# A change to a kernel

A Trainium2 kernel in Tile. Each change is traced through the code before it is run; then its result is given, and at the end why.

## The inputs

From the reference program:

~~~python
kernel_name = 'mk_gnn_preln_d1_gnn_r8_57709c'
_drawn_inputs = setup_inputs
def setup_inputs(seed: int=0):
    np.random.seed(seed)
    _w = jnp.asarray
    def _rec_inputs():
        import jax
        import jax.numpy as jnp
        _gk = jax.random.key(seed)
        x = -0.0003713 + 1 * jax.random.normal(jax.random.fold_in(_gk, 1), (12500, 128), jnp.float32)
        src = jax.random.randint(jax.random.fold_in(_gk, 2), (200000,), 0, 12500, jnp.int32)
        dst = jax.random.randint(jax.random.fold_in(_gk, 3), (200000,), 0, 12500, jnp.int32)
        _o = jnp.argsort(dst, stable=True)
        src = src[_o]
        dst = dst[_o]
        return (x, src, dst)
    x, src, dst = _rec_inputs()
    def _L0_gnn_setup():
        import jax, jax.numpy as jnp
        import numpy as np
        N, E, D, H = (12500, 75000, 128, 512)
        key = jax.random.key(seed)
        ks = jax.random.split(key, 9)
        s = 0.05
        return {'z': jax.random.normal(ks[0], (N, D), dtype=jnp.float32), 'edge_index': jax.random.randint(ks[1], (2, E), 0, N, dtype=jnp.int64), 'Wg': jax.random.normal(ks[2], (D, D), dtype=jnp.float32) * s, 'Ws': jax.random.normal(ks[3], (D, D), dtype=jnp.float32) * s, 'bg': jnp.zeros((D,), dtype=jnp.float32), 'W1': jax.random.normal(ks[4], (D, H), dtype=jnp.float32) * s, 'b1': jnp.zeros((H,), dtype=jnp.float32), 'W2': jax.random.normal(ks[5], (H, H), dtype=jnp.float32) * s, 'b2': jnp.zeros((H,), dtype=jnp.float32), 'W3': jax.random.normal(ks[6], (H, D), dtype=jnp.float32) * s, 'b3': jnp.zeros((D,), dtype=jnp.float32)}
    _L0_gnn_all = _L0_gnn_setup()
    _L0_gnn_in = {k: v for k, v in _L0_gnn_all.items() if k in ('Wg', 'Ws', 'bg', 'W1', 'b1', 'W2', 'b2', 'W3', 'b3')}
    del _L0_gnn_all
    return {'x': x, 'src': src, 'dst': dst, 'L0_gnn_Wg': _L0_gnn_in['Wg'], 'L0_gnn_Ws': _L0_gnn_in['Ws'], 'L0_gnn_bg': _L0_gnn_in['bg'], 'L0_gnn_W1': _L0_gnn_in['W1'], 'L0_gnn_b1': _L0_gnn_in['b1'], 'L0_gnn_W2': _L0_gnn_in['W2'], 'L0_gnn_b2': _L0_gnn_in['b2'], 'L0_gnn_W3': _L0_gnn_in['W3'], 'L0_gnn_b3': _L0_gnn_in['b3']}
def setup_inputs(seed=0):
    import zlib
    import numpy as np
    out = dict(_drawn_inputs(seed))
    spreads = {'L0_gnn_bg': (0.0, 0.1),
     'L0_gnn_b1': (0.0, 0.1),
     'L0_gnn_b2': (0.0, 0.1),
     'L0_gnn_b3': (0.0, 0.1)}
    factors = {}
    for name, (base, spread) in spreads.items():
        noise = np.random.default_rng([zlib.crc32(name.encode()), seed]).standard_normal(out[name].shape)
        drawn = base * np.exp(spread * noise) if base else spread * noise
        out[name] = jnp.asarray(drawn.astype(out[name].dtype))
    for name, factor in factors.items():
        out[name] = (out[name] * factor).astype(out[name].dtype)
    return out
~~~

## The kernel

This version passes the check below. Parts that the changes do not touch are left out, as marked.

~~~python
from contextlib import ExitStack
import concourse.bass as bass
import concourse.tile as tile
from concourse import mybir
from concourse._compat import with_exitstack
F32 = mybir.dt.float32
BF16 = mybir.dt.bfloat16
I32 = mybir.dt.int32
U8 = mybir.dt.uint8
AF = mybir.ActivationFunctionType
ALU = mybir.AluOpType
AX = mybir.AxisListType
PSUM = bass.MemoryType.PSUM
P = 128
EPS = 1e-5
CPR = 16
BLK = 512
PIECE = 10
GRP = 8
NRAW = 10
RAW0 = 256
STEP = 112
AHEAD = 26
LATE, SOON = 28, 14
LEAD = 24
QUICK = 1312
SPREAD = 8
BEHIND = 2
EVERY = 4
AT = 3
SHARES = 75, 90
FROM, ENDS = 30, (1480, 1540)
MARGIN = 28
SUMS_AT, BANK = 1 << 25, 2048
AHEAD_OF_USE = 2
EDGE_BANK = 7
TOGETHER = 4
LOADS = 16
TAB_AT = 17728
WINDOWS = ((0, 144), (1496, 88), (1536, 56), (1552, 40))
W_RAW = 160
W = 24
W_MAX = max(W_RAW, *(w for _, w in WINDOWS))
TILE_EVERY = 14
PAST = 255
MAY_BE_OFF = 240
SEEN = 656
TOLD = 14
EARLY, WINDOW_BUFS = 5, 6
NCOPY = 4
GPIECE = 16
GAHEAD = 3
def windowed(ctx, tc, x, src, dst, Wg, Ws, bg, W1, b1, W2, b2, W3, b3, out, flag):
    nc = tc.nc
    N, D = x.shape
    (E,) = src.shape
    H = W1.shape[1]
    HM = H // P
    NT = -(-N // P)
    NP = NT * P
    ROW = CPR * P
    NROW = -(-E // ROW)
    FULL = E // ROW
    REST = E - FULL * ROW
    NCH = -(-E // P)
    LAST = E - (NCH - 1) * P
    NCOL = NROW * CPR
# ... lines 68 to 71 left out
    def raw(c):
        return RAW0 <= c < RAW1 and (c - RAW0) % STEP < GRP
    def first(w, span=per):
        return (span - w) // 2
    def window(c):
        if raw(c):
            return per * (c - c % GRP) + first(W_RAW, per * GRP), W_RAW
        w = [w for c0, w in WINDOWS if c0 <= c][-1]
        return per * c + first(w), w
    each = E // N
    spans = [(first(W_RAW, per * GRP) - per * GRP, W_RAW + per * GRP), *((first(w) - per, w + per) for _, w in WINDOWS)]
# ... lines 83 to 90 left out
    lanes = ([], [])
    slots = [c for c in range(AT, NCH, EVERY) if FROM <= c < max(ENDS) and not raw(c)]
    within = [sum(c < end for c in slots) for end in ENDS]
    owed = [0.5] * 3
    for c in slots:
        shares = [n / k * (c < end) for n, k, end in zip(SHARES, within, ENDS)]
        owed = [o + n for o, n in zip(owed, [*shares, 1 - sum(shares)])]
        kind = max(range(3), key=lambda k: owed[k])
# ... lines 99 to 101 left out
    apart = sum(lanes, [])
    blocks, n = [], 0
    for w in [BLK] * (N // BLK - 1) + [BLK // 2] + [P] * 2 + [P - 16]:
        blocks.append((n, w))
        n += w
    blocks.append((n, N - n))
    assert 0 < N - n <= P
    reach = [[] for _ in blocks]
    for c in range(NCH):
        lo, w = window(c)
        for b, (n, m) in enumerate(blocks):
            if lo < n + m and lo + w > n:
                reach[b].append(c)
    across = [[c for c in reach[b] if c in reach[b + 1]] for b in range(len(blocks) - 1)] + [[]]
    inside = [[c for c in cs if c not in across[b] and (b == 0 or c not in across[b - 1])] for b, cs in enumerate(reach)]
    assert all(sum(c in cs for cs in across + inside) == 1 for c in range(NCH))
    def edge_span(b):
        spans = [window(c) for c in across[b]]
        return min(lo for lo, _ in spans), max(lo + w for lo, w in spans)
    CYCLE = BLK // per
    evenly = [b for b in range(len(blocks) - 1) if (b + 1) * BLK == blocks[b + 1][0]]
    edge_from = min((c - CYCLE * b for b in evenly for c in across[b]), default=0)
    edge_long = max((c - CYCLE * b for b in evenly for c in across[b]), default=0) - edge_from + 1
    SPOTS = range(CPR, max(across[evenly[-1]]) // CPR * CPR + CPR)
    def origin(b, at_edge):
        if at_edge:
            return blocks[b + 1][0] - BLK // 2 if b in evenly else edge_span(b)[0]
        return blocks[b][0]
    for b, (n, m) in enumerate(blocks):
# ... lines 131 to 135 left out
    dram = ctx.enter_context(tc.tile_pool(name="dram", bufs=1, space=bass.MemoryType.DRAM))
    const = ctx.enter_context(tc.tile_pool(name="const", bufs=1))
    raws = ctx.enter_context(tc.tile_pool(name="raws", bufs=1))
    rows_in = ctx.enter_context(tc.tile_pool(name="rows_in", bufs=AHEAD))
    ps_c = ctx.enter_context(tc.tile_pool(name="ps_c", bufs=1, space=PSUM))
    ps_a = ctx.enter_context(tc.tile_pool(name="ps_a", bufs=2, space=PSUM))
    ps_m = ctx.enter_context(tc.tile_pool(name="ps_m", bufs=4, space=PSUM))
    ps_b = ctx.enter_context(tc.tile_pool(name="ps_b", bufs=1, space=PSUM))
    rsrc = const.tile([P, NRAW, GRP], I32, name="rsrc")
    rdst = const.tile([P, NRAW, GRP], I32, name="rdst")
# ... lines 146 to 149 left out
    setup = tc.tile_pool(name="setup", bufs=1)
    sp = setup.__enter__()
    jp = sp.tile([P, P], I32, name="jp")
    nc.gpsimd.iota(jp, pattern=[[1, P]], base=0, channel_multiplier=-1)
    lane_i = sp.tile([P, W_MAX], I32, name="lane_i")
    nc.gpsimd.iota(lane_i, pattern=[[1, W_MAX]], base=0, channel_multiplier=0)
    chunk_i = sp.tile([NROW, CPR], I32, name="chunk_i")
    nc.gpsimd.iota(chunk_i, pattern=[[1, CPR]], base=0, channel_multiplier=CPR)
    cycle_i = sp.tile([NROW, CPR], I32, name="cycle_i")
    nc.gpsimd.iota(cycle_i, pattern=[[1, CPR]], base=CYCLE - edge_from, channel_multiplier=CPR)
    raw_i = sp.tile([P, NRAW], I32, name="raw_i")
    nc.gpsimd.iota(raw_i, pattern=[[per * STEP, NRAW]], base=window(RAW0)[0], channel_multiplier=0)
    raw_rows = []
    for g in range(NRAW):
        t = raws.tile([P, GRP, D], F32, name=f"raw{g}")
# ... lines 165 to 170 left out
    ident = const.tile([P, P], F32, name="ident")
    nc.vector.tensor_scalar(ident, jp, 0.0, None, op0=ALU.is_equal)
    eps = const.tile([P, 1], F32, name="eps")
    nc.vector.memset(eps, EPS)
    shared = ps_c.tile([P, BLK], F32, name="shared")
# ... lines 176 to 178 left out
    nc.vector.tensor_copy(lane, lane_i)
    def flat(t):
        return t.rearrange("p a b -> p (a b)")
    htab = dram.tile([NP, D], F32, name="htab")
    bytes_at = dram.tile([ahead_of + NROW * ROW + past_end], U8, name="bytes_at")
    tab = const.tile([P, NP], F32, name="tab")
    scol = const.tile([P, NCOL], I32, name="scol")
    places = const.tile([NROW, CPR // EVERY, P], I32, name="places")
    dloc = const.tile([P, NCOL], F32, name="dloc")
    partner = const.tile([P, NROW, CPR // EVERY], F32, name="partner")
    OHS = 5
    oh_bufs = [const.tile([P, GRP, W], F32, name=f"oh{i}") for i in range(OHS)]
    near = const.tile([P, NRAW, GRP], F32, name="near")
    degs = const.tile([P, NT], F32, name="degs")
    found = const.tile([P, NT], F32, name="found")
    firsts = const.tile([NROW, CPR], F32, name="firsts")
    bases = const.tile([NROW, CPR], I32, name="bases")
    spots = const.tile([NROW, CPR], I32, name="spots")
    zeros = const.tile([P, P], BF16, name="zeros")
    nc.vector.memset(zeros, 0.0)
    begins = const.tile([1, NT], I32, name="begins")
    parity = const.tile([P, 2], F32, name="parity")
    for i in range(2):
        nc.vector.tensor_scalar(parity[:, i : i + 1], jp[:, :1], -1.0, float(i * P), op0=ALU.mult, op1=ALU.add)
    def spread(f, k):
        return f[:, :, None].to_broadcast([P, k, D])
    def centre(pool, xt, k, stats, bufs=2):
        nc.vector.tensor_reduce(stats[:, 0], xt, AX.X, ALU.add)
        nc.vector.scalar_tensor_tensor(xt, spread(stats[:, 0], k), -1.0 / D, xt, op0=ALU.mult, op1=ALU.add)
        sq = (pool.tile([P, PIECE, D], F32, name="sq") if bufs > 1 else pool.tile([P, GRP, W_RAW], F32, name="ohr", bufs=1)[:, :, :D])[:, :k]
        if bufs > 1:
            nc.scalar.activation(sq, xt, AF.Square)
        else:
            nc.vector.tensor_tensor(sq, xt, xt, op=ALU.mult)
        nc.vector.tensor_reduce(stats[:, 1], sq, AX.X, ALU.add)
    def factors(stats):
        nc.scalar.activation(stats[:, 1], stats[:, 1], AF.Sqrt, bias=eps, scale=1.0 / D)
        nc.vector.reciprocal(stats[:, 1], stats[:, 1])
    def scale(h, xt, k, stats):
        nc.vector.scalar_tensor_tensor(h, xt, 0.0, spread(stats[:, 1], k), op0=ALU.max, op1=ALU.mult)
    with tc.tile_pool(name="ln", bufs=2) as ln:
        def indices(name, a, pad, keep):
            r = sp.tile([NROW, ROW], I32, name="idx_raw")
# ... lines 222 to 233 left out
            else:
                r8 = sp.tile([NROW, ROW], U8, name="r8")
# ... lines 236 to 238 left out
                past = sp.tile([1, max(ahead_of, past_end)], U8, name="past")
# ... lines 240 to 242 left out
            rf = sp.tile([NROW, ROW], F32, name="idx_f")
            nc.vector.tensor_copy(rf, r)
            if name == "dst":
                by_chunk = rf.rearrange("r (q p) -> r q p", p=P)
                nc.vector.tensor_copy(firsts, by_chunk[:, :, 0])
                base = sp.tile([NROW, CPR], F32, name="base")
# ... lines 249 to 254 left out
                ):
                    i = sp.tile([NROW, CPR], I32, name=f"in_bank{len(in_bank)}")
                    nc.vector.tensor_scalar(i, base, float(shift), None, op0=ALU.add)
                    nc.vector.tensor_scalar(i, i, span - 1, None, op0=ALU.bitwise_and)
                    f = sp.tile([NROW, CPR], F32, name=f"in_bank_f{len(in_bank)}")
# ... lines 260 to 263 left out
                at_edge = sp.tile([NROW, CPR], F32, name="at_edge")
# ... lines 265 to 268 left out
                nc.vector.tensor_tensor(
                    by_chunk, by_chunk, base[:, :, None].to_broadcast([NROW, CPR, P]), op=ALU.subtract
                )
            for q0 in range(0, CPR, 4):
                p = ps_m.tile([P, 4, P], F32, name="pm")
                for q in range(4):
                    nc.tensor.transpose(p[:, q, :NROW], rf[:, (q0 + q) * P : (q0 + q + 1) * P], ident[:NROW, :NROW])
                keep(q0, p[:, :, :NROW].rearrange("p q r -> p r q"))
            if name == "dst":
                firsts_of = sp.tile([NROW, CPR // EVERY, P], F32, name="firsts_of")
                nc.vector.memset(firsts_of[:, :, : P // 2], -1.0)
                nc.vector.tensor_copy(firsts_of[:, :, P // 2 :], by_chunk[:, AT::EVERY, : P // 2])
                p = ps_m.tile([P, 4, P], F32, name="pm")
                for q in range(CPR // EVERY):
                    nc.tensor.transpose(p[:, q, :NROW], firsts_of[:, q, :], ident[:NROW, :NROW])
                nc.vector.tensor_copy(partner, p[:, : CPR // EVERY, :NROW].rearrange("p q r -> p r q"))
        def by_row(t):
            return t.rearrange("p (r q) -> p r q", q=CPR)
        def keep_src(q0, p):
            nc.vector.tensor_copy(by_row(scol)[:, :, q0 : q0 + 4], p)
        def keep_dst(q0, p):
            nc.vector.tensor_copy(by_row(dloc)[:, :, q0 : q0 + 4], p)
        pieces = [(0, 4), (4, PIECE - 4)] + [(t, min(PIECE, NT - t)) for t in range(PIECE, NT, PIECE)]
        for i, (t0, k) in enumerate(pieces):
            xt = ln.tile([P, PIECE, D], F32, name="xt", bufs=3)
            whole = min(N - t0 * P, k * P) // P
            rest = min(N - t0 * P, k * P) - whole * P
            if rest:
                nc.vector.memset(xt[:, whole, :], 0.0)
            nc.sync.dma_start(xt[:, :whole, :], x[t0 * P : (t0 + whole) * P, :].rearrange("(t p) d -> p t d", p=P))
            if rest:
                nc.sync.dma_start(xt[:rest, whole, :], x[(t0 + whole) * P : N, :])
            if i == 1:
                indices("src", src, 0, keep_src)
            stats = ps_a.tile([P, BLK], F32, name="agg")[:, : 2 * k].rearrange("p (s t) -> p s t", s=2)
# ... lines 304 to 306 left out
            h = ln.tile([P, PIECE, D], F32, name="h", bufs=2)
            scale(h[:, :k], xt, k, stats)
            nc.sync.dma_start(htab[t0 * P : (t0 + k) * P, :].rearrange("(t p) d -> p t d", p=P), h[:, :k])
            for a in range(0, k, 4):
                n = min(4, k - a)
                p = ps_m.tile([P, 4, P], F32, name="pm")
                for t in range(n):
                    nc.tensor.transpose(p[:, t, :], h[:, a + t, :], ident)
                nc.scalar.copy(tab[:, (t0 + a) * P : (t0 + a + n) * P], p[:, :n, :].rearrange("p t n -> p (t n)"))
        number = sp.tile([NROW, CPR], F32, name="number")
        nc.vector.tensor_copy(number, chunk_i)
        lo, hi, more = (sp.tile([NROW, CPR], F32, name=n) for n in ("lo", "hi", "more"))
# ... lines 319 to 325 left out
        nc.vector.tensor_scalar(lo, lo, 0.0, None, op0=ALU.max)
        nc.vector.tensor_scalar(hi, hi, float(N - W), None, op0=ALU.min)
        indices("dst", dst, pad_dst, keep_dst)
        steps = dloc[:, RAW0:RAW1].rearrange("p (u k) -> p u k", k=STEP)
        nc.vector.tensor_copy(near, steps[:, :, :GRP])
        nc.vector.tensor_tensor(
            steps[:, :, :GRP], rdst, raw_i[:, :, None].to_broadcast([P, NRAW, GRP]), op=ALU.subtract
        )
    setup.__exit__(None, None, None)
    wg = const.tile([P, D], F32, name="wg")
    nc.scalar.dma_start(wg, Wg)
    ws = const.tile([P, D], F32, name="ws")
    nc.scalar.dma_start(ws, Ws)
    w1 = const.tile([P, H], F32, name="w1")
    nc.scalar.dma_start(w1, W1)
    w2 = const.tile([P, HM, H], F32, name="w2")
    nc.scalar.dma_start(w2, W2.rearrange("(k p) f -> p k f", p=P))
    w3 = const.tile([P, HM, D], F32, name="w3")
    nc.scalar.dma_start(w3, W3.rearrange("(k p) f -> p k f", p=P))
    bgc = const.tile([P, 1], F32, name="bgc")
    nc.scalar.dma_start(bgc, bg.rearrange("(p o) -> p o", o=1))
    b1c = const.tile([P, HM], F32, name="b1c")
    b2c = const.tile([P, HM], F32, name="b2c")
    for m in range(HM):
        nc.scalar.dma_start(b1c[:, m : m + 1], b1[m * P : (m + 1) * P].rearrange("(p o) -> p o", o=1))
        nc.scalar.dma_start(b2c[:, m : m + 1], b2[m * P : (m + 1) * P].rearrange("(p o) -> p o", o=1))
    b3c = const.tile([P, 1], F32, name="b3c")
    nc.scalar.dma_start(b3c, b3.rearrange("(p o) -> p o", o=1))
    first_only = const.tile([P, 2], F32, name="first_only")
    nc.vector.memset(first_only[:, :1], -1.0)
    nc.vector.memset(first_only[:, 1:], 0.0)
    both_first = const.tile([P, 2], F32, name="both_first")
    nc.vector.memset(both_first[:, :1], 1.0)
    nc.vector.memset(both_first[:, 1:], 0.0)
    ident_ones = const.tile([P, 1], F32, name="ident_ones")
    nc.vector.memset(ident_ones, 1.0)
    ed = ctx.enter_context(tc.tile_pool(name="ed", bufs=3))
    ml = ctx.enter_context(tc.tile_pool(name="ml", bufs=2))
    rows_t, ohs, acc = {}, {}, {}
    class pe:
        def matmul(*a, **k):
            tc.keep_in_program_order(nc.tensor.matmul(*a, **k))
        def transpose(*a, **k):
            tc.keep_in_program_order(nc.tensor.transpose(*a, **k))
    def sp_dma(*a):
        tc.keep_in_program_order(nc.sync.dma_start(*a))
    def gather(c):
        r = rows_in.tile([P, D], F32, name="rows")
        nc.gpsimd.indirect_dma_start(
            out=r, out_offset=None, in_=htab,
            in_offset=bass.IndirectOffsetOnAxis(ap=scol[:, c : c + 1], axis=0),
        )
        rows_t[c] = r
    def offsets(lane, c, p0):
        r, q = divmod(c, CPR)
        kind = (mybir.EngineType.Activation, mybir.EngineType.DVE)[lane]
        loads, vs = nc.values_load_multi_w_load_instructions(
            places[r : r + 1, q // EVERY, p0 : p0 + LOADS], engines=[kind], min_val=TAB_AT,
            max_val=TAB_AT + (N - 1) * 4,
            skip_runtime_bounds_check_because="src holds rows of x, as the indirect DMAs take it to",
        )
        for ld in loads:
            if lane and last:
                tc.add_manual_dep(
# ... lines 390 to 393 left out
        vs = [v.with_bounds(min_val=TAB_AT, max_val=TAB_AT + (N - 1) * 4, guaranteed_mod_val=0, out_of_modulus=4) for v in vs]
        return enumerate(vs, p0)
    columns, last = {}, []
    def two(lane, c, p0):
        by_pair = columns[c].rearrange("p (t i) -> p i t", t=2)
        at_v = dict(offsets(lane, c, p0))
        for p in range(p0, p0 + LOADS, 2):
            a, b = (tab[:, bass.ds((at_v[q] - TAB_AT) // 4, 1)] for q in (p, p + 1))
            yield p, by_pair[:, p // 2], a, b
    def column_copies():
        for c in lanes[0]:
            columns[c] = ed.tile([P, P], F32, name="cols1", bufs=4)
            for p0 in range(0, P, LOADS):
                for p, to, a, b in two(0, c, p0):
                    act.activation(to, both_first, AF.Identity, bias=b, scale=a)
                    if (p + 2) % TOGETHER == 0:
                        yield
    def column_pairs():
        for c in lanes[1]:
            columns[c] = ed.tile([P, P], F32, name="cols2", bufs=6)
            for p0 in range(0, P, LOADS):
                for p, to, a, b in two(1, c, p0):
                    last[:] = [tc.keep_in_program_order(nc.vector.scalar_tensor_tensor(
                        to, first_only, a, b.to_broadcast([P, 2]), op0=ALU.mult, op1=ALU.subtract
                    ))]
                yield
    def turn(c):
        pt, both = ps_m.tile([P, 4, P], F32, name="pm"), columns.pop(c)
        pe.transpose(pt[:, 0, :], both, ident)
        r = ed.tile([P, D], F32, name="turned", bufs=6)
        act.activation(r, pt[:, 0, :], AF.Copy, scale=-1.0 if c in lanes[0] else 1.0)
        rows_t[c] = r
    class act:
        def activation(*a, **k):
            tc.keep_in_program_order(nc.scalar.activation(*a, **k))
        def copy(*a):
            tc.keep_in_program_order(nc.scalar.copy(*a))
    def raw_stats(i):
        return stats_raw[:, :, i * GRP : (i + 1) * GRP]
    def raw_scaled(i):
        h = raw_rows[i]
        scale(h, h, GRP, raw_stats(i))
        for j in range(GRP):
            rows_t[RAW0 + i * STEP + j] = h[:, j]
    nearby, newest = {}, []
    def onehot(g):
        k = min(GRP, NCH - g * GRP)
        is_raw = raw(g * GRP)
        w = W_RAW if is_raw else W
        oh = ed.tile([P, GRP, W_RAW], F32, name="ohr", bufs=1) if is_raw else oh_bufs[g % OHS]
        newest[:] = [nc.vector.tensor_tensor(
            oh[:, :k, :w], lane[:, None, :w].to_broadcast([P, k, w]),
            dloc[:, g * GRP : g * GRP + k][:, :, None].to_broadcast([P, k, w]), op=ALU.is_equal,
        )]
        for c in range(g * GRP, g * GRP + k):
            if c in lanes[0] or c in lanes[1]:
                r, q = divmod(c, CPR)
                nc.vector.scalar_tensor_tensor(
                    oh[:, c % GRP, :W], lane[:, :W], partner[:, r, q // EVERY : q // EVERY + 1], oh[:, c % GRP, :W],
# ... lines 453 to 455 left out
    def told_begins():
        less = flat(ed.tile([P, GRP, W_RAW], F32, name="ohr", bufs=1)).bitcast(U8)
        less = less[:NROW, : NT * CPR].rearrange("r (t q) -> r t q", q=CPR)
        nc.vector.scalar_tensor_tensor(
            less, firsts[:, None, :].to_broadcast([NROW, NT, CPR]), 1.0 / P,
            lane[:NROW, :NT, None].to_broadcast([NROW, NT, CPR]), op0=ALU.mult, op1=ALU.is_lt,
        )
        many = degs[:NROW, :]
        nc.vector.tensor_reduce(many, less, AX.X, ALU.add)
        p = flat(ps_m.tile([P, 4, P], F32, name="pm"))
        pe.matmul(p[:1, :NT], ident_ones[:NROW], many, start=True, stop=True)
        nc.vector.tensor_scalar(begins, p[:1, :NT], float(P), float(ahead_of - P - MAY_BE_OFF), op0=ALU.mult, op1=ALU.add)
    told = {}
    def seen(t):
# ... lines 470 to 478 left out
        w = ed.tile([P, SEEN], U8, name="nearby", bufs=WINDOW_BUFS)
        at_v = bytes_at[bass.ds(told.pop(t), (P - 1) * each + SEEN)]
        sp_dma(w, bass.AP(tensor=at_v.tensor, offset=at_v.offset, ap=[[each, P], [1, SEEN]]))
        nearby[t] = w
    def tallied(t):
# ... lines 484 to 487 left out
        if newest:
            tc.add_manual_dep(
# ... lines 490 to 496 left out
    def checked():
# ... lines 498 to 501 left out
        ext = const.tile([P, 2, k], F32, name="ext")
        nc.vector.memset(ext, 0.0)
        for i, (part, w) in enumerate(parts):
# ... lines 505 to 510 left out
        worst = const.tile([P, 2], F32, name="worst")
# ... lines 512 to 514 left out
    def outside(worst):
        k = N - (NT - 1) * P
        nc.vector.tensor_reduce(worst[:, 1:], found[:, : NT - 1], AX.X, ALU.add)
        nc.vector.tensor_tensor(worst[:k, 1:], worst[:k, 1:], found[:k, NT - 1 :], op=ALU.add)
        p = flat(ps_m.tile([P, 4, P], F32, name="pm"))
        pe.matmul(p[:1, :2], ident_ones, worst, start=True, stop=True)
        missed = const.tile([1, 1], F32, name="missed")
        nc.vector.tensor_scalar(missed, p[:1, 1:2], float(E), None, op0=ALU.not_equal)
        nc.vector.tensor_tensor(flag, p[:1, :1], missed, op=ALU.max)
    rds = {}
    def count(b):
        n, m = blocks[b]
        t0, t1 = n // P, -(-(n + m) // P)
        dg = flat(ps_m.tile([P, 4, P], F32, name="pm"))
        for t in range(t0, t1):
            pe.transpose(dg[:, (t - t0) * P : (t - t0 + 1) * P], degs[:, t : t + 1].to_broadcast([P, P]), ident)
        rd = ml.tile([P, BLK], F32, name="rd", bufs=2)
        act.copy(rd[:, :m], dg[:, n - t0 * P : n - t0 * P + m])
        rds[b] = rd
    edge = {}
    places_of = {}
    def fetch(c):
        r, q = divmod(c, CPR)
        k = next((i for i in range(q, CPR) if raw(r * CPR + i) or r * CPR + i == NCH), CPR)
        least, most = (SUMS_AT, SUMS_AT + 8 * BANK - 4) if c in SPOTS else (0, N - W)
        loads, vs = nc.values_load_multi_w_load_instructions(
            (spots if c in SPOTS else bases)[r : r + 1, q:k], engines=[mybir.EngineType.PE], min_val=least, max_val=most,
            skip_runtime_bounds_check_because="brought between its ends on VectorE",
        )
        for ld in loads:
            tc.keep_in_program_order(ld)
        places_of.update(enumerate(vs, c))
    def fetch_ahead(c):
        for d in range(1, AHEAD_OF_USE + 1):
            if c + d < NCH and not raw(c + d) and c + d not in places_of:
                fetch(c + d)
                return
    def place(c, b, at_edge, a0, a1):
        o = origin(b, at_edge)
        lo, w = window(c)
        if raw(c):
            return slice(max(lo, a0) - o, min(lo + w, a1) - o), slice(max(lo, a0) - lo, min(lo + w, a1) - lo)
        if c not in places_of:
            fetch(c)
        most = min(lo + w, a1) - W
        least = min(max(lo, a0), most)
        at_v = places_of.pop(c)
        if c in SPOTS:
            first_at = SUMS_AT + BANK * (EDGE_BANK if at_edge else 2 - b % 2)
            at_v = at_v.with_bounds(
                min_val=first_at + 4 * (least - o), max_val=first_at + 4 * (most - o), guaranteed_mod_val=0, out_of_modulus=4
            )
            return bass.ds((at_v - first_at) // 4, W), slice(0, W)
        return bass.ds(at_v.with_bounds(min_val=least, max_val=most) - o, W), slice(0, W)
    def cleared(pool, name, w, at=0):
        t = pool.tile([P, BLK], F32, name=name)
        pe.matmul(
            t[:, at : at + w], zeros, zeros[:, :1].to_broadcast([P, w]), start=True, stop=False, skip_group_check=True
        )
        return t
    def add(c):
        rows, oh = rows_t.pop(c), ohs[c // GRP][:, c % GRP]
        b = min(b for b, cs in enumerate(reach) if c in cs)
        n, m = blocks[b]
        if c in across[b]:
            e0, e1 = edge_span(b)
            if c == across[b][0]:
                edge[b] = cleared(ps_b, "edge", e1 - e0, e0 - origin(b, True))
            to, of = place(c, b, True, e0, e1)
            pe.matmul(
                edge[b][:, to], rows, oh[:, of], start=False, stop=(c == across[b][-1]), skip_group_check=True
            )
            if c == across[b][-1]:
                sums = ed.tile([P, 288], F32, name="sums", bufs=4)
                e = e0 - origin(b, True)
                act.copy(sums[:, : e1 - e0], edge.pop(b)[:, e : e + e1 - e0])
                edges[b] = sums
            return
        if b not in acc:
            acc[b] = cleared(ps_a, "agg", m)
        to, of = place(c, b, False, n, n + m)
        pe.matmul(
            acc[b][:, to], rows, oh[:, of], start=False, stop=(c == inside[b][-1]), skip_group_check=True
        )
    edges = {}
    def merged(b, mT):
        n, m = blocks[b]
        rd = rds.pop(b)
        parts = []
        if inside[b]:
            spans = [window(c) for c in inside[b]]
            parts.append((max(min(lo for lo, _ in spans), n), min(max(lo + w for lo, w in spans), n + m), acc[b], n))
        for e in (b - 1, b):
            if e >= 0 and across[e]:
                e0, e1 = edge_span(e)
                parts.append((max(e0, n), min(e1, n + m), edges[e], e0))
        cuts = sorted({a for a0, a1, _, _ in parts for a in (a0, a1)})
        for a0, a1 in zip(cuts, cuts[1:]):
# ... lines 613 to 618 left out
            nc.vector.tensor_tensor(out, s, rd[:, a0 - n : a1 - n], op=ALU.mult)
    xss, stores = {}, []
    def own_part(b):
        n0, n = blocks[b]
        whole = n // P
        if n == BLK:
            xb = ml.tile([P, BLK // P, D], F32, name="xb")
        else:
            xb = ml.tile([P, -(-n // P), D], F32, name=f"xs{b}", bufs=1)
        if whole:
            sp_dma(xb[:, :whole, :], x[n0 : n0 + whole * P, :].rearrange("(t p) d -> p t d", p=P))
        if n > whole * P:
            sp_dma(xb[: n - whole * P, whole, :], x[n0 + whole * P : n0 + n, :])
        xss[b] = xb
    mTs, h0s, h1s, h2s, h3s = {}, {}, {}, {}, {}
    def costs(b):
        n = blocks[b][1]
        return n, 4 * (n / 2400 + 0.003), 0.5 + n / 1200 + (BEHIND if at < lanes[0][-1] else 0)
    def wide(b):
        return (P, 2) if blocks[b][1] <= P else (BLK, 1)
    def mean(b):
        n, mm, hop = costs(b)
        yield 0, 0
        size, bufs = wide(b)
        mTs[b] = ml.tile([P, size], F32, name=f"mT_{size}", bufs=bufs)
        merged(b, mTs[b])
    def part0(b):
        n, mm, hop = costs(b)
        n0 = blocks[b][0]
        yield mm, 0
        p0 = flat(ps_m.tile([P, 4, P], F32, name="pm"))
        pe.matmul(p0[:, :n], ws, tab[:, n0 : n0 + n], start=True, stop=False)
        yield mm, n / 90
        pe.matmul(p0[:, :n], wg, mTs.pop(b)[:, :n], start=False, stop=True)
        size, bufs = wide(b)
        h0s[b] = ml.tile([P, size], F32, name=f"h0_{size}", bufs=bufs)
        act.activation(h0s[b][:, :n], p0[:, :n], AF.Relu, bias=bgc)
    def part1(b, spread):
        n, mm, hop = costs(b)
        size, bufs = wide(b)
        h0, h1s[b] = h0s.pop(b), ml.tile([P, HM, size], F32, name=f"h1_{size}", bufs=bufs)
        for m in range(HM):
            if spread and m > 1:
                yield 0, 0
            yield mm, hop if m == 0 else 0
            p1 = flat(ps_m.tile([P, 4, P], F32, name="pm"))
            pe.matmul(p1[:, :n], w1[:, m * P : (m + 1) * P], h0[:, :n], start=True, stop=True)
            act.activation(h1s[b][:, m, :n], p1[:, :n], AF.Tanh, bias=b1c[:, m : m + 1])
    def part2(b):
        n, mm, hop = costs(b)
        size, bufs = wide(b)
        if n == BLK:
            own_part(b)
        h1, h2s[b] = h1s.pop(b), ml.tile([P, HM, size], F32, name=f"h2_{size}", bufs=bufs)
        for m in range(HM):
            p2 = flat(ps_m.tile([P, 4, P], F32, name="pm"))
            for kk in range(HM):
                yield mm, hop if m == 0 and kk == HM - 1 else 0
                pe.matmul(
                    p2[:, :n], w2[:, kk, m * P : (m + 1) * P], h1[:, kk, :n], start=(kk == 0), stop=(kk == HM - 1)
                )
            act.activation(h2s[b][:, m, :n], p2[:, :n], AF.Tanh, bias=b2c[:, m : m + 1])
    def part3(b):
        n, mm, hop = costs(b)
        h2 = h2s.pop(b)
        p3 = flat(ps_m.tile([P, 4, P], F32, name="pm"))
        for kk in range(HM):
            yield mm, hop if kk == HM - 1 else 0
            pe.matmul(p3[:, :n], w3[:, kk, :], h2[:, kk, :n], start=(kk == 0), stop=(kk == HM - 1))
        size, bufs = wide(b)
        h3s[b] = ml.tile([P, size], F32, name=f"h3_{size}", bufs=bufs)
        act.activation(h3s[b][:, :n], p3[:, :n], AF.Identity, bias=b3c)
    def part4(b):
        n0, (n, mm, hop) = blocks[b][0], costs(b)
        k, whole = -(-n // P), n // P
        rest = n - whole * P
        xb, h3 = xss.pop(b), h3s.pop(b)
        yield k * 0.25, hop
        po = ps_m.tile([P, BLK // P, P], F32, name="pm")
        for t in range(k):
            r = min(P, n - t * P)
            pe.matmul(po[:r, t, :], h3[:, t * P : t * P + r], ident, start=True, stop=True, skip_group_check=True)
        o = ml.tile([P, BLK // P, D], F32, name="o")
        if whole:
            nc.vector.tensor_tensor(o[:, :whole], po[:, :whole], xb[:, :whole], op=ALU.add)
            stores.append((at, out[n0 : n0 + whole * P, :].rearrange("(t p) d -> p t d", p=P), o[:, :whole, :]))
        if rest:
            nc.vector.tensor_tensor(o[:rest, whole], po[:rest, whole], xb[:rest, whole], op=ALU.add)
            stores.append((at, out[n0 + whole * P : n0 + n, :], o[:rest, whole, :]))
    def one_by_one(*parts):
        for part in parts:
            yield from part()
    def layers(b, prev, older):
        part = lambda f, *a: lambda: f(*a)
        of = lambda block, *parts: [] if block is None else [part(f, block) for f in parts]
        if reach[b][-1] + LEAD < QUICK:
            return one_by_one(
                part(mean, b), *of(older, part3), part(part0, b), *of(prev, part2), *of(older, part4),
                part(part1, b, True),
            )
        return one_by_one(
            *of(older, part3), *of(prev, part2), *of(older, part4), *of(prev, part3, part4),
            part(mean, b), part(part0, b), part(part1, b, False), *of(b, part2, part3, part4),
        )
    order = [c for c in range(NCH) if not raw(c) and c not in apart]
    def load_times(lane):
        use = [sum(o < c for o in order) for c in lanes[lane]]
        if not use:
            return
        step = (use[-1] - use[0]) // max(1, len(use) - 1)
        use = [max(FROM - 46 + MARGIN, use[0] - step), *use]
        some = LOADS if lane else TOGETHER
        for i in range(len(lanes[lane])):
            for k in range(P // some):
                yield max(FROM - 30, use[i] + (use[i + 1] - use[i]) * k * some // P - (MARGIN + GRP if lane else MARGIN))
    loading = [
        (loads, list(load_times(i))) for i, loads in enumerate((column_copies(), column_pairs()))
# ... lines 736 to 740 left out
    def store(upto):
        while stores and stores[0][0] <= upto:
            sp_dma(*stores.pop(0)[1:])
    def soonest():
        two = work[: 2 if len(work) > 1 and work[1][3] < work[0][3] and work[0][4] else 1]
        return min(two, key=lambda w: max(w[2], now), default=None)
    def go_on(w):
        nonlocal now
        if w:
            now = max(now, w[2]) + w[1]
            w[1:4] = *next(w[0], (None, 0)), w[3] + 1
            w[2] += now
            if w[1] is None:
                work.remove(w)
# ... lines 755 to 760 left out
    for c in range(NCH):
        g = c // GRP
        at = c
        store(c - (SOON if c >= QUICK else LATE))
        if c % GRP == 0 and g + 2 < ngrp:
            onehot(g + 2)
# ... lines 767 to 774 left out
        if c % (GRP // 2) == 0 and g + 2 < ngrp:
            copies, times = loading[1]
            while times and times[0] <= behind:
                times.pop(0)
                next(copies, 0)
        while c % GRP == GRP // 2 and counted < len(blocks) and reach[counted][-1] // GRP <= g + (c >= QUICK):
            count(counted)
            counted += 1
        while nxt < len(order) and nxt < behind + AHEAD:
            gather(order[nxt])
            nxt += 1
        if not raw(c) and c not in apart:
            behind += 1
            copies, times = loading[0]
            while times and times[0] <= behind:
                times.pop(0)
                next(copies, 0)
            while turns and turns[0][0] <= behind:
                turn(turns.pop(0)[1])
        if c >= QUICK:
            there = 7.5 + 1.251 * (NRAW * GRP + order.index(c)) if c not in apart else 0
            if c == QUICK:
                now = there - SPREAD
            while soonest() and max(now, soonest()[2]) < there:
                go_on(soonest())
            now = max(now, there) + 0.27
        add(c)
        lead = LEAD if c < QUICK else 2
        if done < len(blocks) and (c - lead if across[done] else c) >= reach[done][-1]:
            quick = reach[done][-1] + LEAD >= QUICK
            prev, older = (i if i >= 0 and reach[i][-1] + LEAD < QUICK else None for i in (done - 1, done - 2))
            older = None if quick and prev is None else older
            work.append([layers(done, prev, older), 0, 0, 0, quick and blocks[done][1] <= P])
            done += 1
        if c % TILE_EVERY == 1 and c // TILE_EVERY < NT:
# ... lines 810 to 812 left out
            if c // TILE_EVERY + EARLY < NT:
                seen(c // TILE_EVERY + EARLY)
        if c < QUICK:
            if c % 2 == 0:
                go_on(work[0] if work else None)
# ... lines 818 to 825 left out
def general(ctx, tc, x, src, dst, Wg, Ws, bg, W1, b1, W2, b2, W3, b3, out):
    nc = tc.nc
    N, D = x.shape
    (E,) = src.shape
    H = W1.shape[1]
    HM = H // P
    assert D == P and H % P == 0
    NT = -(-N // P)
    NP = NT * P
    TAIL = N - (NT - 1) * P
    NR = NP + P
    ROW = CPR * P
    NROW = -(-E // ROW)
    FULL = E // ROW
    REST = E - FULL * ROW
    NGROUP = -(-E // (NCOPY * P))
    assert NROW <= P and NT <= P and TAIL < P and REST
    dram = ctx.enter_context(tc.tile_pool(name="g_dram", bufs=1, space=bass.MemoryType.DRAM))
    const = ctx.enter_context(tc.tile_pool(name="g_const", bufs=1))
    keep = ctx.enter_context(tc.tile_pool(name="g_keep", bufs=1))
    htab = dram.tile([NP, D], F32, name="htab")
    agg = [dram.tile([NR, D], F32, name=f"agg{j}") for j in range(NCOPY)]
    jp = const.tile([P, P], I32, name="jp")
    nc.gpsimd.iota(jp, pattern=[[1, P]], base=0, channel_multiplier=-1)
    ident = const.tile([P, P], F32, name="ident")
    nc.vector.tensor_scalar(ident, jp, 0.0, None, op0=ALU.is_equal)
    before = const.tile([P, P], F32, name="before")
    nc.vector.tensor_scalar(before, jp, 0.0, None, op0=ALU.is_lt)
    lane_i = const.tile([P, P], I32, name="lane_i")
    nc.gpsimd.iota(lane_i, pattern=[[1, P]], base=0, channel_multiplier=0)
    lane = const.tile([P, P], BF16, name="lane")
    nc.vector.tensor_copy(lane, lane_i)
    spare_i = const.tile([P, 1], I32, name="spare_i")
    nc.gpsimd.iota(spare_i, pattern=[[1, 1]], base=NP, channel_multiplier=1)
    spare = const.tile([P, 1], F32, name="spare")
    nc.vector.tensor_copy(spare, spare_i)
    eps = const.tile([P, 1], F32, name="eps")
# ... lines 863 to 865 left out
    for i, (t0, nt) in enumerate(pieces):
        xt = keep.tile([P, nt, D], F32, name=f"x{i}")
        rows = min(N - t0 * P, nt * P)
# ... lines 869 to 875 left out
    cols_pool = tc.tile_pool(name="g_cols", bufs=1)
    cols = cols_pool.__enter__()
    setup = tc.tile_pool(name="g_setup", bufs=1)
    sp = setup.__enter__()
    raw = {}
    for name, a, pad in (("src", src, 0), ("dst", dst, N)):
        r = sp.tile([NROW, ROW], I32, name=f"{name}_raw")
# ... lines 883 to 889 left out
    wg = const.tile([P, D], F32, name="wg")
    nc.scalar.dma_start(wg, Wg)
    ws = const.tile([P, D], F32, name="ws")
    nc.scalar.dma_start(ws, Ws)
    w1 = const.tile([P, H], F32, name="w1")
    nc.scalar.dma_start(w1, W1)
    w2 = const.tile([P, HM, H], F32, name="w2")
    nc.scalar.dma_start(w2, W2.rearrange("(k p) f -> p k f", p=P))
    w3 = const.tile([P, HM, D], F32, name="w3")
    nc.scalar.dma_start(w3, W3.rearrange("(k p) f -> p k f", p=P))
    bgc = const.tile([P, 1], F32, name="bgc")
    nc.scalar.dma_start(bgc, bg.rearrange("(p o) -> p o", o=1))
    b1c = const.tile([P, HM], F32, name="b1c")
    b2c = const.tile([P, HM], F32, name="b2c")
# ... lines 904 to 906 left out
    b3r = const.tile([P, D], F32, name="b3r")
    nc.scalar.dma_start(b3r, bass.AP(tensor=b3.tensor, offset=b3.offset, ap=[[0, P], [1, D]]))
    ZC = NR * D // P // 9
    zero = sp.tile([P, ZC], F32, name="zero")
    nc.gpsimd.memset(zero, 0.0)
    for j in range(NCOPY):
        flat = agg[j].rearrange("(p r) d -> p (r d)", p=P)
# ... lines 914 to 916 left out
    NCOL = NROW * CPR
    dcol = cols.tile([P, NROW, CPR], F32, name="dcol")
    scol = cols.tile([P, NROW, CPR], I32, name="scol")
    ps_tr = tc.tile_pool(name="g_ps_tr", bufs=2, space=PSUM)
    pst = ps_tr.__enter__()
    for name, col in (("src", scol), ("dst", dcol)):
        rf = sp.tile([NROW, ROW], F32, name=f"{name}_f", tag="rf")
        nc.vector.tensor_copy(rf, raw[name])
        for q0 in range(0, CPR, 4):
            p = pst.tile([P, 4, P], F32, name="tr")
# ... lines 927 to 931 left out
    to_spare = cols.tile([P, NCOL], F32, name="to_spare")
    nc.vector.tensor_scalar(to_spare, dcol, -1.0, spare, op0=ALU.mult, op1=ALU.add)
    dint = sp.tile([P, NCOL], I32, name="dint")
    nc.vector.tensor_copy(dint, dcol)
    part = sp.tile([P, NCOL], I32, name="part")
    nc.vector.tensor_scalar(part, dint, P - 1, None, op0=ALU.bitwise_and)
    dlow = cols.tile([P, NCOL], BF16, name="dlow")
    nc.vector.tensor_copy(dlow, part)
    part2 = sp.tile([P, NCOL], I32, name="part2", tag="part")
    nc.vector.tensor_scalar(part2, dint, 7, None, op0=ALU.logical_shift_right)
    dhigh = cols.tile([P, NCOL], BF16, name="dhigh")
    nc.vector.tensor_copy(dhigh, part2)
    hT = []
    with tc.tile_pool(name="g_ln", bufs=2) as ln:
        for i, (t0, nt) in enumerate(pieces):
            st = ln.tile([P, GPIECE, 6], F32, name="st")
            mv = ln.tile([P, GPIECE, 2], F32, name="mv")
# ... lines 949 to 951 left out
            rstd = ln.tile([P, GPIECE], F32, name="rstd")
            shift = ln.tile([P, GPIECE], F32, name="shift")
# ... lines 954 to 958 left out
            h = ln.tile([P, GPIECE, D], F32, name="h")
# ... lines 960 to 964 left out
            ht = keep.tile([P, nt * P], F32, name=f"hT{i}")
            for a in range(0, nt, 4):
                k = min(4, nt - a)
                p = pst.tile([P, 4, P], F32, name="tr")
# ... lines 969 to 977 left out
    rdeg = keep.tile([P, NT], F32, name="rdeg")
    G = NCOPY
    with (
        tc.tile_pool(name="g_ed", bufs=2) as ed,
        tc.tile_pool(name="g_ed_in", bufs=GAHEAD + 1) as ed_in,
        tc.tile_pool(name="g_ps_b", bufs=2, space=PSUM) as ps_b,
        tc.tile_pool(name="g_ps_s", bufs=2, space=PSUM) as ps_s,
        tc.tile_pool(name="g_ps_d", bufs=1, space=PSUM) as ps_d,
    ):
        deg = ps_d.tile([P, NT], F32, name="deg")
        def gather(g):
            rows = ed_in.tile([P, G, D], F32, name="rows")
            for j in range(G):
                c = g * G + j
                nc.gpsimd.indirect_dma_start(
                    out=rows[:, j, :], out_offset=None, in_=htab,
                    in_offset=bass.IndirectOffsetOnAxis(ap=scol[:, c : c + 1], axis=0),
                )
            return rows
        def add(g, rows):
            cs = slice(g * G, (g + 1) * G)
            across = ps_b.tile([P, G, P], F32, name="across")
# ... lines 1000 to 1002 left out
            same = ed.tile([P, G, P], F32, name="same")
# ... lines 1004 to 1006 left out
            dup = ed.tile([P, G, P], F32, name="dup")
            nc.vector.tensor_tensor(dup, same, before[:, None, :].to_broadcast([P, G, P]), op=ALU.mult)
            cnt = ed.tile([P, G], F32, name="cnt")
            nc.vector.tensor_reduce(cnt, dup, AX.X, ALU.add)
            off = ed.tile([P, G], F32, name="off")
            nc.vector.scalar_tensor_tensor(off, cnt, 0.0, to_spare[:, cs], op0=ALU.is_gt, op1=ALU.mult)
            idx = ed.tile([P, G], I32, name="idx", bufs=4)
            nc.vector.tensor_tensor(idx, off, dcol[:, cs], op=ALU.add)
            sums = ps_s.tile([P, G, D], F32, name="sums")
            for j in range(G):
                nc.tensor.matmul(sums[:, j, :], same[:, j, :], rows[:, j, :], start=True, stop=True)
            sums_sb = ed.tile([P, G, D], F32, name="sums_sb", bufs=4)
# ... lines 1019 to 1024 left out
            low = ed.tile([P, G, P], BF16, name="low")
# ... lines 1026 to 1029 left out
            high = ed.tile([P, G, NT], BF16, name="high")
# ... lines 1031 to 1047 left out
    with (
        tc.tile_pool(name="g_ml_in", bufs=3) as ml_in,
        tc.tile_pool(name="g_ml", bufs=2) as ml,
        tc.tile_pool(name="g_ps_t", bufs=2, space=PSUM) as ps_t,
        tc.tile_pool(name="g_ps_m", bufs=4, space=PSUM) as ps_m,
        tc.tile_pool(name="g_ps_o", bufs=2, space=PSUM) as ps_o,
    ):
        for t0 in range(0, NT, 4):
# ... lines 1056 to 1058 left out
            parts = ml_in.tile([P, NCOPY, 4, D], F32, name="parts")
# ... lines 1060 to 1064 left out
            mean = ml.tile([P, 4, D], F32, name="mean")
            nc.vector.tensor_tensor(mean[:, :k], parts[:, 0, :k], parts[:, 1, :k], op=ALU.add)
            other = ml.tile([P, 4, D], F32, name="other")
# ... lines 1068 to 1072 left out
            pt = ps_t.tile([P, 4, P], F32, name="pt")
            for t in range(k):
                nc.tensor.transpose(pt[:, t, :], mean[:, t, :], ident)
            mT = ml.tile([P, 4 * P], F32, name="mT")
            nc.vector.tensor_copy(mT[:, :n], pt[:, :k, :].rearrange("p t n -> p (t n)"))
            p0 = ps_m.tile([P, 4 * P], F32, name="pm")
            nc.tensor.matmul(p0[:, :n], ws, hT[i][:, a * P : a * P + n], start=True, stop=False)
            nc.tensor.matmul(p0[:, :n], wg, mT[:, :n], start=False, stop=True)
            h0 = ml.tile([P, 4 * P], F32, name="h0")
            nc.scalar.activation(h0[:, :n], p0[:, :n], AF.Relu, bias=bgc)
            h1 = ml.tile([P, HM, 4 * P], F32, name="h1")
            for m in range(HM):
                p1 = ps_m.tile([P, 4 * P], F32, name="pm")
                nc.tensor.matmul(p1[:, :n], w1[:, m * P : (m + 1) * P], h0[:, :n], start=True, stop=True)
                nc.scalar.activation(h1[:, m, :n], p1[:, :n], AF.Tanh, bias=b1c[:, m : m + 1])
            h2 = ml.tile([P, HM, 4 * P], F32, name="h2")
            for m in range(HM):
                p2 = ps_m.tile([P, 4 * P], F32, name="pm")
# ... lines 1091 to 1096 left out
            po = ps_o.tile([P, 4, D], F32, name="po")
# ... lines 1098 to 1103 left out
            o = ml.tile([P, 4, D], F32, name="o")
# ... lines 1105 to 1112 left out
def gnn_kernel(ctx: ExitStack, tc: tile.TileContext, *args):
    nc = tc.nc
    keep = ctx.enter_context(tc.tile_pool(name="flags", bufs=1))
    flag = keep.tile([1, 1], I32, name="flag")
    with ExitStack() as inner:
        windowed(inner, tc, *args, flag)
    outside = nc.values_load(flag, min_val=0, max_val=P)
    with tc.If(outside > 0):
        with ExitStack() as inner:
            general(inner, tc, *args)
_INS = [
# ... lines 1124 to 1126 left out
_OUTS = [((12500, 128), "float32")]
def kernel(**inputs):
# ... lines 1129 to 1135 left out
    for name in _INS:
        a = _np.ascontiguousarray(inputs[name])
        arrays[f"in_{name}_dram"] = a
        args.append(nc.dram_tensor(f"in_{name}_dram", a.shape, _mybir.dt.from_np(a.dtype), kind="ExternalInput").ap())
    for i, (shape, dtype) in enumerate(_OUTS):
        dt = _mybir.dt.from_np(_np.dtype(dtype))
        args.append(nc.dram_tensor(f"out_{i}_dram", shape, dt, kind="ExternalOutput").ap())
# ... lines 1143 to 1148 left out
~~~

## The check

Each version is built for the chip and then run in the instruction-level simulator with its race detector on. The run must end, and the outputs must be finite and agree with the reference within bounds. A version can fail by a data race, a semaphore race, a deadlock, NaN or inf, wrong values, a read of memory that it has not written, or a refusal by the build. The simulator fills memory that was never written with NaN and refuses most reads of bytes that still belong to an earlier tile. Tile gives a tile its slot at its first write; tiles of one tag take their slots in the order in which the code first writes them, while other ready work may be reordered; a deadlock over slots is found when the kernel is built.

## Change 1, to the kernel above

~~~diff
--- before.py
+++ after.py
@@ -28,7 +28,7 @@
 BEHIND = 2
 EVERY = 4
 AT = 3
-SHARES = 75, 90
+SHARES = 74, 90
 FROM, ENDS = 30, (1480, 1540)
 MARGIN = 28
 SUMS_AT, BANK = 1 << 25, 2048
@@ -349,8 +349,8 @@
     for m in range(HM):
         nc.scalar.dma_start(b1c[:, m : m + 1], b1[m * P : (m + 1) * P].rearrange("(p o) -> p o", o=1))
         nc.scalar.dma_start(b2c[:, m : m + 1], b2[m * P : (m + 1) * P].rearrange("(p o) -> p o", o=1))
-    b3c = const.tile([P, 1], F32, name="b3c")
-    nc.scalar.dma_start(b3c, b3.rearrange("(p o) -> p o", o=1))
+    b3r = const.tile([P, D], F32, name="b3r")
+    nc.scalar.dma_start(b3r, bass.AP(tensor=b3.tensor, offset=b3.offset, ap=[[0, P], [1, D]]))
     first_only = const.tile([P, 2], F32, name="first_only")
     nc.vector.memset(first_only[:, :1], -1.0)
     nc.vector.memset(first_only[:, 1:], 0.0)
@@ -630,7 +630,7 @@
         if n > whole * P:
             sp_dma(xb[: n - whole * P, whole, :], x[n0 + whole * P : n0 + n, :])
         xss[b] = xb
-    mTs, h0s, h1s, h2s, h3s = {}, {}, {}, {}, {}
+    mTs, h0s, h1s, h2s = {}, {}, {}, {}
     def costs(b):
         n = blocks[b][1]
         return n, 4 * (n / 2400 + 0.003), 0.5 + n / 1200 + (BEHIND if at < lanes[0][-1] else 0)
@@ -679,25 +679,25 @@
                 )
             act.activation(h2s[b][:, m, :n], p2[:, :n], AF.Tanh, bias=b2c[:, m : m + 1])
     def part3(b):
-        n, mm, hop = costs(b)
-        h2 = h2s.pop(b)
-        p3 = flat(ps_m.tile([P, 4, P], F32, name="pm"))
-        for kk in range(HM):
-            yield mm, hop if kk == HM - 1 else 0
-            pe.matmul(p3[:, :n], w3[:, kk, :], h2[:, kk, :n], start=(kk == 0), stop=(kk == HM - 1))
-        size, bufs = wide(b)
-        h3s[b] = ml.tile([P, size], F32, name=f"h3_{size}", bufs=bufs)
-        act.activation(h3s[b][:, :n], p3[:, :n], AF.Identity, bias=b3c)
+        xb, k = xss[b], -(-blocks[b][1] // P)
+        yield 0, 0
+        nc.vector.tensor_tensor(xb[:, :k], xb[:, :k], b3r[:, None, :].to_broadcast([P, k, D]), op=ALU.add)
     def part4(b):
         n0, (n, mm, hop) = blocks[b][0], costs(b)
         k, whole = -(-n // P), n // P
         rest = n - whole * P
-        xb, h3 = xss.pop(b), h3s.pop(b)
-        yield k * 0.25, hop
+        xb, h2 = xss.pop(b), h2s.pop(b)
         po = ps_m.tile([P, BLK // P, P], F32, name="pm")
-        for t in range(k):
-            r = min(P, n - t * P)
-            pe.matmul(po[:r, t, :], h3[:, t * P : t * P + r], ident, start=True, stop=True, skip_group_check=True)
+        for kk in range(HM):
+            yield k * 0.3, hop if kk == HM - 1 else 0
+            for t in range(k):
+                r = min(P, n - t * P)
+                pe.matmul(
+                    po[:r, t, :], h2[:, kk, t * P : t * P + r], w3[:, kk, :],
+                    start=(kk == 0 and t == 0), stop=(kk == HM - 1), skip_group_check=True,
+                )
+        if not late(b):
+            yield 0, 0
         o = ml.tile([P, BLK // P, D], F32, name="o")
         if whole:
             nc.vector.tensor_tensor(o[:, :whole], po[:, :whole], xb[:, :whole], op=ALU.add)
@@ -705,6 +705,8 @@
         if rest:
             nc.vector.tensor_tensor(o[:rest, whole], po[:rest, whole], xb[:rest, whole], op=ALU.add)
             stores.append((at, out[n0 + whole * P : n0 + n, :], o[:rest, whole, :]))
+    def late(b):
+        return reach[b][-1] + LEAD >= QUICK
     def one_by_one(*parts):
         for part in parts:
             yield from part()
~~~

### Trace

1. The diff, hunk by hunk.
- `SHARES` 75 becomes 74: which chunks go to `lanes[0]`, `lanes[1]` or the gather order.
- `b3c` [128,1] becomes `b3r` [128,128] in `const`, filled by a scalar-queue DMA with a partition step of 0.
- The dictionary `h3s` goes.
- `part3`: the w3 matmuls, the `pm` tile, `h3_{size}` and the Identity activation go. A VectorE add of `b3r` into `xss[b]` in place comes.
- `part4`: the transposing matmuls by `ident` go. Sixteen matmuls with h2 as stationary operand and w3 as moving operand write `po` (tag `pm`), with `start` only at kk = 0, t = 0. An extra yield follows when `not late(b)`.
- `late(b)` is new.

2. SHARES. Is a lane left malformed? `owed` still gets shares that sum to 1 for each slot, and `max` picks one kind each time. One chunk moves from lane 0 to elsewhere. Both `columns` and `rows_t` are driven by the lists, so they follow. The lines that fill the lanes and `turns` are left out. The printed lines show no constant tied to 75.

3. `b3r`. The AP `[[0, P], [1, D]]` reads b3[0..127] for each partition: 128 elements, exactly b3's D. Repeating a source is allowed for a DMA, and the destination names each element once. It is written before any `part3` in program order, and the dependency between the DMA and the VectorE read is tracked. Space: `const` grows by 480 bytes per partition, while `ml` loses `h3_512` (1 × 2048) and `h3_128` (2 × 512), 3072 bytes. The total shrinks.

4. PSUM flags in `part4`. `po` is [128, 4, 128] F32, 2048 bytes, one bank. Do the t = 1..3 groups accumulate onto stale data? For n = 512, kk = 0: t = 0 has start=True and writes columns 0..127 on partitions 0..127, which clears the bits of the whole bank in all four quadrants. The t = 1 matmul has start=False, finds clear bits at columns 128..255 and overwrites; t = 2 and 3 likewise. At kk = 1, 2, 3 the bits are set and the products add. The Trainium skill gives this idiom for groups in disjoint columns of one bank: first_mm on only the first matmul issued there. PE writes land in program order and `pe.matmul` keeps it. For n = 256, k = 2, the same holds. For n = 112 or 100, k = 1, so only t = 0 exists. Correct.

5. Matmul orientation. `h2[:, kk, t*P : t*P+r]` is [128 features, r nodes], stationary. `w3[:, kk, :]` is [128 features, 128 outputs]. The product is [r nodes, 128 outputs], which is what `po[:r, t, :]` needs. The bias lies along outputs, that is along the free dimension, and `b3r` has it there on all partitions. The sum x + b3 + h2·W3 matches the old result. All operands are F32 in SBUF, and the output is fp32 in PSUM.

6. Who writes `xss[b]` before `part3` reads it? For n == BLK, `own_part(b)` is in `part2(b)`. On the early path `prev` runs `part2` while the next block is layered, and that block is `older` one step later, where `part3` comes first. On the late path the lists put `part2` before `part3` in each case. `part3` is a generator, so its `xss[b]` lookup happens when it starts, after `part2` is exhausted. For smaller blocks the call to `own_part` stands in lines left out; the old `part4` also needed it, but slightly later. `xb` has two slots on the early path: older's is popped in `part4`, prev's is loaded in `part2` before that. Two are live, which fits. The h2 tiles now live from `part2` of a block to its `part4`.

7. Do h2 slots suffice on the early path? `wide` gives bufs 1 for n = 512. The early order is: older `part3`, `part0(b)`, prev `part2`, older `part4`. `part2(prev)` writes `h2_512` of prev, while older's h2 is now read by older's `part4`, which comes after. Before the change older's h2 was consumed in `part3`, before prev's `part2`. So with a single `h2_512` slot, prev's first Tanh into h2 needs the slot that older's matmuls, later in program order, still have to read.8. Trace block 2 (early, so `prev` = 1, `older` = 0). Here `h2s[0]` was written in `part2(0)` and holds the only `h2_512` slot. Then `part2(1)` runs: p2 for m = 0 is four matmuls, and `act.activation(h2s[1][:, 0, :n], ...)` is the first write of the new tile. It must wait for the release of `h2s[0]`, which depends on all its readers, among them the sixteen matmuls of `part4(0)`. Could PE get there while the activation waits? PE is held in program order by `tc.keep_in_program_order`. It would fill p2 for m = 0, 1, 2, 3, each a `pm` tile that only an Activation-engine Tanh releases. `act` is also kept in program order, so none after the blocked one runs. `ps_m` has bufs=4. `po` needs a fifth slot, and the turns and counts in between need more. So `po` waits for a p2 tile, p2 waits for the Tanh, the Tanh waits for the h2 slot, and the slot waits for the matmuls into `po`. The cycle closes on every schedule.

9. Remaining place: the in-place add reads `xb[:, :k]` on all 128 partitions. Block widths are 23 × 512, 256, 128, 128, 112, and 12500 − 12400 = 100. For n = 112, `own_part` has whole = 0 and loads only `xb[:112, 0, :]`; for n = 100 only 100 rows. The whole printed `own_part` has no memset. `part3` thus reads partitions 112..127 and 100..127 unwritten. The old `part4` read only `xb[:rest, whole]`. That would be a second fault, met only at the last blocks and when the kernel runs.

10. Weighing. The h2 slot cycle arises at the third block, is certain from the kept PE and Activation orders, and slot deadlocks are found when the kernel is built. The unwritten rows of `xs26` and `xs27` would be refused later, in the simulator. `b3r`, the flags and the orientation hold. The forecast is a deadlock first, with the unwritten read ranked second.

Verdict before the run: it deadlocks (chance of passing: 2 in 100).

### Result

The version deadlocked.

~~~text
DeadlockException: Deadlock detected!
Tile pm_13353 (needed by I-13405, InstMatmult from kernel.py::367) is waiting for a slot of tag 'pm' (without tag= or offset=, a tile's tag is its name) of pool 'ps_m' (bufs=4); all of that tag's slots are held by pm_12594, pm_13004, pm_13067, pm_13289.
Tile rows_13570 (needed by I-13573, InstDMACopy from kernel.py::374) is waiting for a slot of tag 'rows' (without tag= or offset=, a tile's tag is its name) of pool 'rows_in' (bufs=26); all of that tag's slots are held by rows_12115, rows_12159, rows_12245, rows_12255, rows_12272, rows_12435, rows_12445, rows_12452, rows_12503, rows_12595, rows_12604, rows_12649, rows_12782, rows_12825, rows_12834, rows_12912, rows_13005, rows_13014, rows_13059, rows_13195, rows_13238, rows_13247, rows_13295, rows_13354, rows_13396, rows_13406.
Tile h2_512_12593 (needed by I-13003, InstActivation from kernel.py::428) is waiting for a slot of tag 'h2_512' (without tag= or offset=, a tile's tag is its name) of pool 'ml' (bufs=1); all of that tag's slots are held by h2_512_9564.
Tile nearby_15242 (needed by I-15243, InstDMACopy from kernel.py::371) is waiting for a slot of tag 'nearby' (without tag= or offset=, a tile's tag is its name) of pool 'ed' (bufs=6); all of that tag's slots are held by nearby_11570, nearby_12253, nearby_12918, nearby_13623, nearby_13875, nearby_14588.
If the tiles on a line above must be live at the same time, raise bufs= for their tag or give some of them another tag.
  line 1145, in kernel: with _tile.TileContext(nc) as tc:
~~~

## Trying a fix

Steps 7 and 8 found it: `h2_512_12593` (I-13003, line 428) waits on single-slot `h2_512_9564`, and the stuck Tanh backs up `pm`. A repair must run older's `part4` before prev's `part2` in both lists; a second slot costs 8192 bytes. Step 9's rows need bounding too.

~~~diff
--- before.py
+++ after.py
@@ -680,7 +680,7 @@
             act.activation(h2s[b][:, m, :n], p2[:, :n], AF.Tanh, bias=b2c[:, m : m + 1])
     def part3(b):
-        xb, k = xss[b], -(-blocks[b][1] // P)
+        xb, k, r = xss[b], -(-blocks[b][1] // P), min(P, blocks[b][1])
         yield 0, 0
-        nc.vector.tensor_tensor(xb[:, :k], xb[:, :k], b3r[:, None, :].to_broadcast([P, k, D]), op=ALU.add)
+        nc.vector.tensor_tensor(xb[:r, :k], xb[:r, :k], b3r[:r, None, :].to_broadcast([r, k, D]), op=ALU.add)
     def part4(b):
         n0, (n, mm, hop) = blocks[b][0], costs(b)
@@ -716,9 +716,9 @@
         if reach[b][-1] + LEAD < QUICK:
             return one_by_one(
-                part(mean, b), *of(older, part3), part(part0, b), *of(prev, part2), *of(older, part4),
+                part(mean, b), *of(older, part3), part(part0, b), *of(older, part4), *of(prev, part2),
                 part(part1, b, True),
             )
         return one_by_one(
-            *of(older, part3), *of(prev, part2), *of(older, part4), *of(prev, part3, part4),
+            *of(older, part3, part4), *of(prev, part2, part3, part4),
             part(mean, b), part(part0, b), part(part1, b, False), *of(b, part2, part3, part4),
         )
~~~

Every reader of older's h2 now precedes prev's first Tanh in the kept PE order, so the slot frees without a later instruction. The add touches only the 112 and 100 loaded rows. Space is unchanged. An early block still takes 31 yields, 32 steps with the end, which just fits 64 chunks at one step per two. The remaining risk is `po` holding a `pm` slot across yields, and left-out lines tied to `SHARES`; both look small. Chance of passing: 85 in 100.

The patched version passed the check.

The pass, in the simulator and not on a chip, confirms the new order and the row bound together; neither was run alone, so the bound is not proven by itself. The patch cures the fault and gives up no part of the change, only issuing prev's `part2` after older's `part4`. "An early block still takes 31 yields" holds from block 2 on, against 30 before the change; the fit rests partly on left-out lines. The word "must" in the try is too strict: a second `h2_512` slot would also let the Tanh go on, if its 8192 bytes fit, but it was not tried. The Tanh runs on the Activation engine, so what the kept PE order places after older's readers is the `part2` matmuls that feed it.

## Why change 1 failed

Tiles of one tag are first written in code order, as the slot rule says, and a slot is freed only after its last reader; the message bears it out. In the kernel before the change, the w3 matmuls stood in `part3`, ahead of prev's `part2`, so one `h2_512` slot was enough.

On a chip. The build stops while the instructions are being ordered, so no program exists and nothing reaches a chip.

The trace in hindsight. The forecast was right, and by the real cause. Steps 7 and 8 decided it.

Step 8 is likely false in "It would fill p2 for m = 0, 1, 2, 3". `pm_12594` follows `h2_512_12593` and `pm_13004` follows I-13003, so these are likely m = 0 and 1. `pm_13353` is likely m = 2 and found no slot; `pm_13067` and `pm_13289` are likely other users of the tag. So PE stops before `po`, and the cycle needs no slot for it.

Step 2 is likely false in "One chunk moves from lane 0 to elsewhere", except as a net count. A share of 74 alters `owed` at every slot before 1480, so many picks can shift to other chunks; the lines that draw `owed` down are left out.

The second fault, unwritten rows of `xs26` and `xs27` read by `part3`, was never reached, since the build stopped first. The patched version bounds the add to `xb[:r, :k]`. Its pass supports the flags, the orientation and `b3r`; step 2 rested partly on left-out lines.

To carry over. When a change moves the last reader of a tile with `bufs=1` into a later stage of an interleaved pipeline, check that this stage is issued before the next block's first write of the same tag, above all where both engines are kept in program order.
